# A change to a kernel

A Trainium2 kernel in raw Bass. Each change is traced through the code before it is run; then its result is given, and at the end why.

## The inputs

From the reference program:

~~~python
kernel_name = 'mk_adaln_d1_jaxref_r4_f00bca'
_drawn_inputs = setup_inputs
def setup_inputs(seed: int=0):
    np.random.seed(seed)
    _w = jnp.asarray
    def _L0_attn_setup():
        import jax, jax.numpy as jnp
        import numpy as np
        EPS = 1e-08
        def _combine(c1, c2):
            a1, b1 = c1
            a2, b2 = c2
            return (a1 * a2, a2 * b1 + b2)
        key = jax.random.key(seed)
        ks = jax.random.split(key, 5)
        B, S, D = (4, 512, 256)
        H = 2 * D
        x = jax.random.normal(ks[0], (B, S, D), dtype=jnp.float32)
        rms_scale = jnp.ones((D,), dtype=jnp.float32)
        split_scale = jax.random.uniform(ks[1], (D,), dtype=jnp.float32)
        W_K = jax.random.normal(ks[2], (D, H), dtype=jnp.float32) * D ** (-0.5)
        W_ugg = jax.random.normal(ks[3], (D, 3 * H), dtype=jnp.float32) * D ** (-0.5)
        W_out = jax.random.normal(ks[4], (H, D), dtype=jnp.float32) * H ** (-0.5)
        return {'x': x, 'rms_scale': rms_scale, 'split_scale': split_scale, 'W_K': W_K, 'W_ugg': W_ugg, 'W_out': W_out}
    _L0_attn_in = _L0_attn_setup()
    def _L0_ffn_setup():
        import jax, jax.numpy as jnp
        import numpy as np
        N_EMBED = 256
        FFN_HIDDEN = 1024
        NUM_EXPERTS = 8
        TOP_K = 2
        key = jax.random.key(seed)
        ks = jax.random.split(key, 8)
        d, f, E = (N_EMBED, FFN_HIDDEN, NUM_EXPERTS)
        s_d = 1.0 / np.sqrt(d)
        s_f = 1.0 / np.sqrt(f)
        return {'x': jax.random.normal(ks[0], (2, 512, d), dtype=jnp.float32), 'Wg': jax.random.uniform(ks[1], (d, E), jnp.float32, -s_d, s_d), 'bg': jax.random.uniform(ks[2], (E,), jnp.float32, -s_d, s_d), 'W1': jax.random.uniform(ks[3], (E, d, f), jnp.float32, -s_d, s_d), 'b1': jax.random.uniform(ks[4], (E, f), jnp.float32, -s_d, s_d), 'W2': jax.random.uniform(ks[5], (E, f, d), jnp.float32, -s_f, s_f), 'b2': jax.random.uniform(ks[6], (E, d), jnp.float32, -s_f, s_f)}
    _L0_ffn_in = _L0_ffn_setup()
    _L0_c = _w((lambda *s: np.random.randn(*s).astype(np.float32) * 0.05)(4, 256))
    _L0_wmod = _w((lambda *s: np.random.randn(*s).astype(np.float32) * 0.05)(256, 6 * 256) * 256 ** (-0.5))
    _d = {'L0_attn_x': _L0_attn_in['x'], 'L0_attn_rms_scale': _L0_attn_in['rms_scale'], 'L0_attn_split_scale': _L0_attn_in['split_scale'], 'L0_attn_W_K': _L0_attn_in['W_K'], 'L0_attn_W_ugg': _L0_attn_in['W_ugg'], 'L0_attn_W_out': _L0_attn_in['W_out'], 'L0_ffn_Wg': _L0_ffn_in['Wg'], 'L0_ffn_bg': _L0_ffn_in['bg'], 'L0_ffn_W1': _L0_ffn_in['W1'], 'L0_ffn_b1': _L0_ffn_in['b1'], 'L0_ffn_W2': _L0_ffn_in['W2'], 'L0_ffn_b2': _L0_ffn_in['b2'], 'L0_c': _L0_c, 'L0_wmod': _L0_wmod}
    _x0 = _d['L0_attn_x']
    _d['L0_attn_x'] = jax.random.normal(jax.random.fold_in(jax.random.key(seed), 1), (4, 1024, 256), dtype=_x0.dtype)
    del _x0
    return _d
def setup_inputs(seed=0):
    import zlib
    import numpy as np
    out = dict(_drawn_inputs(seed))
    spreads = {'L0_attn_rms_scale': (1.0, 0.6)}
    factors = {'L0_attn_split_scale': 4.433,
     'L0_attn_W_K': 8.0,
     'L0_ffn_bg': 8.0,
     'L0_ffn_b1': 25.42,
     'L0_ffn_b2': 8.0}
    for name, (base, spread) in spreads.items():
        noise = np.random.default_rng([zlib.crc32(name.encode()), seed]).standard_normal(out[name].shape)
        drawn = base * np.exp(spread * noise) if base else spread * noise
        out[name] = jnp.asarray(drawn.astype(out[name].dtype))
    for name, factor in factors.items():
        out[name] = (out[name] * factor).astype(out[name].dtype)
    return out
~~~

## The kernel

This version passes the check below. Parts that the changes do not touch are left out, as marked.

~~~python
from contextlib import ExitStack
import concourse.bass as bass
from concourse import mybir
F32 = mybir.dt.float32
F32R = mybir.dt.float32r
BF16 = mybir.dt.bfloat16
I32 = mybir.dt.int32
ALU = mybir.AluOpType
ACT = mybir.ActivationFunctionType
AX = mybir.AxisListType.X
D = 256
H = 512
E = 8
# ... lines 14 to 16 left out
TE = 256
MW = 8
DW = D + MW
NG = 8
NB = 4
TOK = NG * T
CAP = TOK
MAGIC = 0x5F3759DF
NE0, NE = 5, 8
SPARE = E * CAP + E * 256
SENT = 16 * 8
KINDS = (("k_ready", 0), ("in_gated", 2), ("scanned", 1), ("o_gated", 3))
X_LOADED = ("x_loaded0", "x_loaded1", "x_loaded2")
SEMAPHORES = (
    "x_loaded0", "x_loaded1", "x_loaded2", "wk_loaded", "wugg_loaded", "wout_loaded", "wmod_loaded", "wmod2_loaded",
    "vec_loaded", "gate_loaded", "b2_loaded0", "b2_loaded1", "const_made", "iota_made", "vec_turned", "vec_copied", "c_sigmoid",
    "c_silu", "scale_made", "mod_made", "mod0_copied", "mod_copied", "mod_guarded", "mod_written", "mod_loaded0",
    "mod_loaded1", "mod_loaded2", "zero_made", "pads_zeroed", "w_high", "w_low", "wout_gated",
    "x_stats", "x_scaled", "h_ready", "h_squared", "rms_ready", "xn_ready", "xn_turned", "xn_high", "xn_low",
    "hx_ready", "main_done", "in_gated", "k_ready", "out_gated", "u_gated", "w_ready", "scanned",
    "o_gated", "projected", "x2_ready", "x2_stored0", "x2_stored1",
    "x2_summed", "x2_mean", "x2_squared", "x2_stats", "x2_scaled", "x2_scaled_last", "h2_ready", "h2_ready_last", "h2_turned", "h2t_copied", "logits_done",
# ... lines 39 to 45 stand in the diff
def build(nc, x, rms, split, W_K, W_ugg, W_out, Wg, bg, W1, b1, W2, b2, c, wmod, out):
    x_rows = x.rearrange("b s d -> (b s) d")
    out_rows = out.rearrange("b s d -> (b s) d")
    Xd = nc.dram_tensor("disp_x", (SPARE + 128, DW), F32, kind="Internal").ap()
    Xm = Xd.rearrange("r (q c) -> (r q) c", c=MW)
    modd = nc.dram_tensor("mod_rows", (NB, 6 * D), F32, kind="Internal").ap()
    def rows(t, g):
        return t[g * T:(g + 1) * T, :].rearrange("(j p) d -> p j d", p=128)
    with ExitStack() as ctx:
        def sb(stack, name, shape, dt=F32):
            return stack.enter_context(nc.sbuf_tensor(name, shape, dt))
        h2all = sb(ctx, "h2all", [128, 4 * NG, DW])
        wraw0 = sb(ctx, "wraw", [128, 4096])
        mb = sb(ctx, "mb", [128, 3, 6 * D])
        x2b = sb(ctx, "x2b", [128, 2, 4, D])
        ident = sb(ctx, "ident", [128, 128])
        upper = sb(ctx, "upper", [128, 128], BF16)
        ones = sb(ctx, "ones", [128, 128], BF16)
        zcol = sb(ctx, "zcol", [128, 1])
# ... lines 65 to 109 left out
        tp = [ctx.enter_context(nc.psum_tensor(f"tp{i}", [128, 512], F32)) for i in range(2)]
        mm = [ctx.enter_context(nc.psum_tensor(f"mm{i}", [128, 512], F32)) for i in range(4)]
# ... lines 112 to 117 left out
        nom = sb(ctx, "nom", [128, 2])
# ... lines 119 to 137 left out
        fh = sb(ctx, "fh", [128, 2, TE], F32R)
        fl = sb(ctx, "fl", [128, 2, TE], F32R)
        gbr = sb(ctx, "gbr", [128, 2, D])
        with ExitStack() as mixing:
            WH = sb(mixing, "WH", [128, 2, 2048], F32R)
            WL = sb(mixing, "WL", [128, 2, 2048], F32R)
            xh[1] = sb(mixing, "xh1", [128, 2, T], F32R)
            xl[1] = sb(mixing, "xl1", [128, 2, T], F32R)
            xb[1] = sb(mixing, "xb1", [128, 4, D])
            hb[2] = sb(mixing, "hb2", [128, 4, D])
            ob = sb(mixing, "ob", [128, T])
            og = sb(mixing, "og", [128, 2, T])
            sqk = sb(mixing, "sqk", [128, 4, D])
            wog[1] = sb(mixing, "wog1", [128, 4, D])
            hb[3] = sb(mixing, "hb3", [128, 4, D])
            kb = sb(mixing, "kb", [128, 4, T + 1])
            sgi = sb(mixing, "sgi", [128, 2, T])
            cy = sb(mixing, "cy", [128, 4])
        SH[1] = sb(ctx, "SH1", [128, 4096], F32R)
        SL[1] = sb(ctx, "SL1", [128, 4096], F32R)
        hl = sb(ctx, "hl", [128, NF, TE], F32R)
# ... lines 159 to 164 stand in the diff
        mtmp = x2f[0:NB, 6 * D:8 * D].rearrange("p (a d) -> p a d", a=2)
        h2f = h2all[:, :, :].rearrange("p a d -> p (a d)")
        wmod_sb = h2f[:, 0:12 * D].rearrange("p (c n) -> p c n", c=2)
        zfill = h2all[:, 31, :]
        wraw = [wraw0[:, :], h2f[:, 0:4096]]
        wat = wraw[0].rearrange("p (c n) -> p c n", c=2)
        em8 = iof[:, 0:32].rearrange("p (j e) -> p j e", j=4)
        ebase = iof[:, 32:64].rearrange("p (j e) -> p j e", j=4)
        thr = iof[:, 64:176].rearrange("p (e m) -> p e m", e=E)
        tq = iof[:, 176:178]
        nom0 = iof[:, 178:180]
        p32 = iof[:, 196:204].rearrange("p (h i) -> p h i", h=2)
        fills = iof[:, 204:207]
        rowsT = tp[0][:, :].rearrange("p (k t) -> p k t", k=2)
        dump = iof[:, 180:196].rearrange("p (j e) -> p j e", j=2)
        S = {name: ctx.enter_context(nc.semaphore("s_" + name)) for name in SEMAPHORES}
        own = {"dve_a": 0, "dve_b": 0, "dve_c": 0, "act_own": 0, "pool_own": 0}
        def past(e, name, n):
            if n > 0:
# ... lines 184 to 222 left out
        def split_high(e, n, q):
# ... lines 224 to 226 left out
            done = S["split_high1" if q < 4 else "split_high2"]
            if q < 4 and n >= 2:
                e.tensor_copy(SH[n % 2][:, r], wraw[n % 2][:, r]).then_inc(done, 1)
            else:
                e.activation(SH[n % 2][:, r], wraw[n % 2][:, r], ACT.Copy).then_inc(done, 1)
        def split_low(e, n, q):
            r = slice(q * 512, (q + 1) * 512)
            e.wait_ge(S["split_high1" if q < 4 else "split_high2"], 4 * n + q % 4 + 1)
            e.tensor_tensor(SL[n % 2][:, r], wraw[n % 2][:, r], SH[n % 2][:, r].bitcast(F32), ALU.subtract)\
                .then_inc(S["split_low1" if q < 4 else "split_low2"], 1)
        def split_done(e, n):
            e.wait_ge(S["split_low1"], 4 * (n + 1))
            e.wait_ge(S["split_low2"], 4 * (n + 1))
        def counts_of(e):
            rs = [e.alloc_register(f"counts{h}") for h in range(2)]
            for h in range(2):
                e.reg_load(rs[h], kpk[0:1, h:h + 1])
            return rs
        def count_of(e, rs, n):
            k, half = (e.alloc_register(f"{name}{n}") for name in ("tiles", "half"))
            e.reg_alu(half, rs[n // (E // 2)], 5 * (n % (E // 2)), ALU.logical_shift_right)
            e.reg_alu(k, half, 1, ALU.logical_shift_right)
            e.reg_alu(k, k, 15, ALU.bitwise_and)
            e.reg_alu(half, half, 1, ALU.bitwise_and)
# ... lines 251 to 260 stand in the diff
        def counter(e, engine, names):
            now = dict.fromkeys(names, 0)
            rl = {}
            def grow(name, by):
                if rl:
                    e.reg_add(rl[name], rl[name], by)
                else:
                    now[name] += by
            def due(name, by=0):
                if by:
                    grow(name, by)
                if rl:
                    e.wait_ge(S[name], rl[name])
                    if engine in ("pool", "sp"):
                        e.sem_inc(S["tick_" + engine], 1)
                elif now[name]:
                    e.wait_ge(S[name], now[name])
            def to_registers():
                for name in names:
                    r = e.alloc_register(f"{engine}_{name}")
                    e.reg_mov(r, now[name])
                    rl[name] = r
            return due, grow, to_registers
# ... lines 284 to 287 left out
        def sp_program(e):
            def load_w1(n):
                raw = wraw[n % 2]
                e.dma_start(raw[:, 0:2048].rearrange("p (c n) -> p c n", c=2),
                            W1[n].rearrange("(c p) n -> p c n", p=128)).then_inc(S[f"raw_loaded{n % 2}"], 16)
            def load_w2(n):
                raw = wraw[n % 2]
# ... lines 295 to 320 left out
            for n in range(E):
                e.dma_start(Xd[n * CAP:n * CAP + 128, :], zfill).then_inc(S["pads_zeroed"], 16)
# ... lines 323 to 328 left out
            load_w1(0)
# ... lines 330 to 333 left out
            for g in range(NG):
# ... lines 335 to 340 left out
                if g == NG - 1:
                    e.wait_ge(S["sent0"], 4 * SENT)
                    load_w1(1)
# ... lines 344 to 346 left out
            r_pos, r_at, r_last, r_end, r_spare = (e.alloc_register("sp_" + k) for k in ("pos", "at", "last", "end", "spare"))
            r_late = [e.alloc_register("sp_late0"), e.alloc_register("sp_late1")]
            due, grow, to_registers = counter(e, "sp", ("rows_turned", "meta_copied"))
            def rows_at(n):
                e.reg_alu(r_at, r_pos, r_last, ALU.min)
                e.reg_add(r_at, r_at, n * CAP)
                e.reg_add(r_pos, r_pos, 128)
                return Xd[bass.ds(e.snap(r_at, min_val=0, max_val=E * CAP - 128), 128), :]
            def early_rows():
                e.reg_alu(r_at, r_pos, r_last, ALU.min)
                e.reg_alu(r_at, r_at, r_spare, ALU.max)
                e.reg_add(r_pos, r_pos, 128)
                return Xd[bass.ds(e.snap(r_at, min_val=0, max_val=SPARE), 128), :]
            def load(n):
                for j in range(2):
                    e.dma_start(xin[:, j, :], rows_at(n)).then_inc(S["rows_loaded"], 16)
            def early_load():
                for j in range(2):
                    e.dma_start(xin[:, j, :], early_rows()).then_inc(S["rows_loaded"], 16)
            def bound(q):
                e.reg_load(r_end, boundi[0:1, q:q + 1])
                e.reg_add(r_last, r_end, -128)
                e.reg_alu(r_spare, r_last, 31, ALU.arith_shift_right)
                e.reg_alu(r_spare, r_spare, SPARE, ALU.bitwise_and)
            e.reg_mov(r_pos, 0)
            e.wait_ge(S["first_bound"], 1)
            bound(0)
            e.wait_ge(S["sent0"], 4 * SENT)
            e.wait_ge(S["sent4"], SENT)
            e.wait_ge(S["pads_sent0"], 32)
            e.wait_ge(S["main_done"], 16 * (NG - 1))
            early_load()
            store_x2(NG - 1)
            for i in range(1, NE):
                e.reg_alu(r_pos, r_pos, r_end, ALU.min)
                due("rows_turned", 1)
                due("meta_copied", 1)
                if i == 3:
                    e.wait_ge(S["second_bound"], 1)
                    e.wait_ge(S["sent5"], SENT)
                    bound(1)
                if i == NE0:
                    e.reg_mov(r_late[0], r_pos)
                    bound(2)
                    e.reg_add(r_end, r_end, CAP)
# ... lines 392 to 401 stand in the diff
                    e.wait_ge(S["x2_stored0"], 16 * (NG // 2))
                    e.wait_ge(S["x2_stored1"], 16 * (NG // 2))
                    e.dma_start(b2b[:, 1:E, :].rearrange("p e d -> p (e d)"),
                                b2[1:E, :].rearrange("e d -> (e d)").partition_broadcast(128)).then_inc(S["b2_loaded1"], 16)
            e.reg_alu(r_pos, r_pos, r_end, ALU.min)
            e.reg_add(r_late[1], r_pos, -CAP)
            e.reg_mov(r_pos, r_late[0])
            e.wait_ge(S["counts_ready"], 1)
            e.reg_load(r_last, nmint[0:1, 0:1])
            e.wait_ge(S["sent6"], 2 * SENT)
            e.wait_ge(S["counts_ready"], 2)
            ks = counts_of(e)
            to_registers()
            for n in range(E):
                if n == 1:
                    e.wait_ge(S["pads_done"], 1)
                if n:
                    e.reg_load(r_last, nmint[0:1, n:n + 1])
                    e.reg_mov(r_pos, r_late[1] if n == 1 else 0)
                def tile(first, parts):
# ... lines 422 to 430 stand in the diff
                if n and n + 2 < E:
                    load_w2(n + 2)
            due("rows_turned", 1)
            due("meta_copied", 1)
            for j in range(2):
                e.dma_start(xin[:, j, :], Xd[0:128, :]).then_inc(S["rows_loaded"], 16)
        def pool_program(e):
            e.memset(ident[:, :], 0.0).then_inc(S["const_made"], 1)
            e.memset(upper[:, :], 1.0).then_inc(S["const_made"], 1)
            e.memset(ones[:, :], 1.0).then_inc(S["const_made"], 1)
            e.memset(zcol[:, :], 0.0).then_inc(S["const_made"], 1)
            e.wait_ge(S["const_made"], 4)
            e.affine_select(out=ident[:, :], in_=ident[:, :], compare_op=ALU.not_equal, fill=1.0, base=0,
                            pattern=[[-1, 128]], channel_multiplier=1).then_inc(S["const_made"], 1)
            e.affine_select(out=upper[:, :], in_=upper[:, :], compare_op=ALU.is_gt, fill=0.0, base=0,
                            pattern=[[1, 128]], channel_multiplier=-1).then_inc(S["const_made"], 1)
            e.memset(csum[:, :], 0.0).then_inc(S["const_made"], 1)
            e.memset(zfill, 0.0).then_inc(S["zero_made"], 1)
            e.iota(ioi[:, 0:32].rearrange("p (j e) -> p j e", j=4), [[0, 4], [1, E]], base=-8,
                   channel_multiplier=0).then_inc(S["iota_made"], 1)
            e.iota(ioi[:, 32:64].rearrange("p (j e) -> p j e", j=4), [[0, 4], [CAP, E]], base=0,
                   channel_multiplier=0).then_inc(S["iota_made"], 1)
            e.iota(ioi[:, 64:176].rearrange("p (e m) -> p e m", e=E), [[0, E], [TE, 14]], base=2 * TE,
                   channel_multiplier=0).then_inc(S["iota_made"], 1)
            e.iota(ioi[:, 176:178], [[128, 2]], base=-127, channel_multiplier=1).then_inc(S["iota_made"], 1)
            e.iota(ioi[:, 180:196].rearrange("p (j e) -> p j e", j=2), [[128, 2], [256, E]], base=E * CAP,
                   channel_multiplier=1).then_inc(S["iota_made"], 1)
            for i in range(E // 2):
                e.memset(p32[:, :, i], float(32 ** i)).then_inc(S["iota_made"], 1)
            e.iota(ioi[:, 178:180], [[128, 2]], base=0, channel_multiplier=0).then_inc(S["iota_made"], 1)
            for i in range(3):
                e.memset(iof[:, 204 + i:205 + i], float((i + 1) * TE)).then_inc(S["iota_made"], 1)
            e.memset(bounds[:, 0:1], 0.0).then_inc(S["iota_made"], 1)
            e.memset(bounds[:, 6:7], float(CAP)).then_inc(S["iota_made"], 1)
# ... lines 465 to 520 left out
            def ln2_modulate_half(half):
                g = NG - 1
                b = g // 2
                e.wait_ge(S["x2_scaled_last"], half + 1)
                hv = h2all[:, 4 * g + 2 * half:4 * g + 2 * half + 2, 0:D]
                link(e, e.tensor_tensor(hv, hv, bc(mod(b, 4), 2), ALU.mult), "pool_own")
                e.tensor_tensor(hv, hv, bc(mod(b, 3), 2), ALU.add).then_inc(S["h2_ready_last"], 1)
            def send(g, half):
# ... lines 529 to 533 left out
                for j in range(4 * g + 2 * half, 4 * g + 2 * half + 2):
# ... lines 535 to 565 left out
            due, grow, to_registers = counter(e, "pool", ("y_ready", "meta_copied", "y_sent0", "y_sent1", "gb_loaded"))
# ... lines 567 to 581 left out
            def add_second():
                due("y_sent0", 16)
                add(1)
                grow("y_sent1", 16)
# ... lines 586 to 606 left out
            with e.If_ne(r_few, 0):
# ... lines 608 to 613 left out
            to_registers()
            for n in range(E):
                def tile(first, parts):
                    if first and n + 1 < E:
                        e.wait_ge(S["split_low1"], 4 * (n + 2))
                        e.wait_ge(S["split_low2"], 4 * (n + 1) + 1)
                        for q in range(5, 8):
                            split_low(e, n + 1, q)
                    add_first()
                    if parts == 2:
                        due("y_ready", 1)
                    gather()
                    if parts == 2:
                        add_second()
                    else:
                        grow("y_sent0", 16)
                if n:
                    tile(True, 2)
                more_tiles(e, ks, n, tile)
            due("gb_loaded", 32)
# ... lines 634 to 640 stand in the diff
                e.wait_ge(S["scale_made"], 1)
                e.activation(WH[:, k, cols], wat[:, k, cols], ACT.Copy, scale=sv[:, k:k + 1]).then_inc(S["w_high"], 1)
            def mod_rows(n):
                e.wait_ge(S["mod_made"], n + 3)
                e.activation(modr[:, n * 512:(n + 1) * 512], mm[n][0:NB, :], ACT.Copy).then_inc(S["mod_copied"], 1)
            def ln1_scale(g):
                e.wait_ge(S["x_stats"], g + 1)
                past(e, "x2_ready", g - 3)
                for j in range(4):
                    i = e.activation(hb[g % 4][:, j, :], xb[g % 3][:, j, :], ACT.Identity,
                                     scale=rsn[:, g % 2, 0, j:j + 1], bias=rsn[:, g % 2, 1, j:j + 1])
                i.then_inc(S["x_scaled"], 1)
            def ln1_square(g):
                e.wait_ge(S["h_ready"], g + 1)
                past(e, "rms_ready", g - 1)
                past(e, "h_squared", g)
                for j in range(4):
                    i = e.activation(sqj[:, j, :], hb[g % 4][:, j, :], ACT.Square, accum_out=ss[:, g % 2, j:j + 1])
                i.then_inc(S["h_squared"], 1)
            def ln1_xn(g):
                e.wait_ge(S["rms_ready"], g + 1)
                past(e, "xn_turned", 2 * g)
                for j in range(4):
                    i = e.activation(xnb[:, j, :], hb[g % 4][:, j, :], ACT.Copy, scale=rin[:, g % 2, j:j + 1])
                i.then_inc(S["xn_ready"], 1)
            def xn_high(g):
                for k in range(2):
                    e.wait_ge(S["xn_turned"], 2 * g + k + 1)
                    past(e, "main_done", 16 * (g - 1))
                    e.activation(xh[g % 2][:, k, :], tp[k][:, :], ACT.Copy).then_inc(S["xn_high"], 1)
            def gates_in(g, hc):
# ... lines 672 to 674 left out
                link(e, e.activation(kb[:, hc, 0:1], kb[:, hc, T:T + 1] if g % 2 else zcol[:, :], ACT.Copy), "act_own")
                e.wait_ge(S["main_done"], 4 * n + 1)
                e.activation(kb[:, hc, 1:T + 1], mm[0][:, :], ACT.Sigmoid).then_inc(S["k_ready"], 1)
                e.wait_ge(S["main_done"], 4 * n + 2)
                past(e, "u_gated", n - 1)
                e.activation(sgi[:, n % 2, :], mm[1][:, :], ACT.Sigmoid).then_inc(S["in_gated"], 1)
            def gate_out(g, hc):
                n = 4 * g + hc
                e.wait_ge(S["main_done"], 4 * n + 4)
                e.activation(mm[3][:, :], mm[3][:, :], ACT.Sigmoid).then_inc(S["out_gated"], 1)
# ... lines 685 to 699 left out
            def ln2_scale_half(half):
                g = NG - 1
                e.wait_ge(S["x2_stats"], NG)
                for j in range(2 * half, 2 * half + 2):
# ... lines 704 to 706 left out
                if half:
                    e.sem_inc(S["x2_scaled"], 1)
            def h2t_copy(g):
                past(e, "logits_done", g)
                for k in range(2):
                    e.wait_ge(S["h2_turned"], 2 * g + k + 1)
                    e.activation(h2T[:, k, :], tp[k][:, :], ACT.Copy).then_inc(S["h2t_copied"], 1)
            def h2t_copy_half(g, half):
                past(e, "logits_done", g)
                e.wait_ge(S["h2_turned"], 2 * g + half + 1)
                e.activation(h2T[:, :, half * 256:(half + 1) * 256], tp[1][:, :].rearrange("p (k t) -> p k t", k=2), ACT.Copy)\
                    .then_inc(S["h2t_copied"], 1)
            def gate_sigmoid(g):
                e.wait_ge(S["gate_diff"], g + 1)
                past(e, "weights_ready", g)
                if g < NG - 2:
                    e.activation(sgw[:, :, :], exw[:, :, :], ACT.Sigmoid).then_inc(S["gate_sigmoid"], 1)
                else:
                    e.activation(sgw[:, :, :], exw[:, :, :], ACT.Tanh, scale=0.5).then_inc(S["gate_sigmoid"], 1)
# ... lines 726 to 731 stand in the diff
            e.activation(vT[:, :], tp[0][:, 0:76], ACT.Copy).then_inc(S["vec_copied"], 1)
            e.wait_ge(S["vec_copied"], 1)
            e.activation(sgc[:, :], vT[:, 68:76], ACT.Sigmoid).then_inc(S["c_sigmoid"], 1)
            ln1_scale(0)
            weights_high(0, 0)
            weights_high(0, 1)
            mod_rows(0)
            ln1_square(0)
            weights_high(1, 0)
            weights_high(1, 1)
            ln1_xn(0)
            mod_rows(1)
            mod_rows(2)
            xn_high(0)
            for g in range(NG):
                gates_in(g, 0)
                if g >= 2:
                    h2t_copy(g - 2)
                gate_out(g, 0)
# ... lines 751 to 792 left out
            def gelu(n, f, parts):
                c_ = slice(0, 128 * parts)
                due("layer1_done", 1)
                due("layer2_done", 1)
                bias = vT[:, n * NF + f:n * NF + f + 1]
                e.activation(hh[:, f, c_], mm[f % 4][:, c_], ACT.Gelu_apprx_tanh, bias=bias)
                e.activation(mm[f % 4][:, c_], mm[f % 4][:, c_], ACT.Gelu_apprx_tanh, bias=bias)\
# ... lines 800 to 816 left out
                    if i == 1 and f == 2:
                        gate_sigmoid(g - 1)
                    if i == 1 and f == 6:
                        h2t_copy_half(g, 0)
                    if i == 2 and f == 0:
                        h2t_copy_half(g, 1)
                    if i == 3 and f == 0:
                        gate_sigmoid(g)
                    if i == 1 and f in (4, 5):
                        split_high(e, 1, f)
                    if i == 2 and f in (2, 4):
                        split_high(e, 1, 5 + f // 2)
                    if i == 2 and f == 6:
                        split_high(e, 1, 0)
                    if i == 3 and f in (2, 4, 6):
                        split_high(e, 1, f // 2)
                high_rows()
            e.wait_ge(S["counts_ready"], 2)
            ks = counts_of(e)
# ... lines 836 to 841 stand in the diff
                            split_high(e, n + 1, f)
                    high_rows()
                if n:
# ... lines 845 to 851 stand in the diff
                e.wait_ge(S["w_low"], 4)
                if n == 0:
                    e.wait_ge(S["mod_copied"], 3)
                    e.wait_ge(S["mod0_copied"], 2)
                for q in range(2 * part, 2 * part + 2):
                    emptied, kind = KINDS[q]
                    past(e, emptied, n)
                    c0 = kind * H + hc * 128
                    for k in range(2):
                        for t, (a, b) in enumerate(((WH, xh), (WH, xl), (WL, xh))):
                            i = e.matmul(mm[q][:, :], a[:, k, c0:c0 + 128], b[g % 2][:, k, :],
                                         start=(k == 0 and t == 0), stop=(k == 1 and t == 2))
                    i.then_inc(S["main_done"], 1)
            def main(g, hc):
                main_part(g, hc, 0)
                main_part(g, hc, 1)
            def turn_xn(g):
                e.wait_ge(S["xn_ready"], g + 1)
                e.wait_ge(S["vec_copied"], 1)
# ... lines 871 to 896 left out
            def turn_h2_half(g, half):
                if g == NG - 1:
                    e.wait_ge(S["h2_ready_last"], half + 1)
# ... lines 900 to 902 left out
                e.wait_ge(S["h2t_copied"], 2 * g + half)
                for k in range(2):
                    for j in range(2):
                        i = e.transpose(tp[1][:, k * 256 + j * 128:k * 256 + (j + 1) * 128],
                                        h2all[:, 4 * g + 2 * half + j, k * 128:(k + 1) * 128], ident[:, :])
# ... lines 908 to 928 left out
                if g in (NG - 3, NG - 2):
                    i = e.matmul(at_base(g), ones[:, :], csum[:, :], start=True, stop=True, skip_group_check=True)
                if g == NG - 1:
                    for j in range(4):
                        e.matmul(at_totals(), ones[:, :], selb[:, j, :], start=(j == 0), stop=False, skip_group_check=True)
                    i = e.matmul(at_totals(), ones[:, :], csum[:, :], start=False, stop=True, skip_group_check=True)
                i.then_inc(S["ranked"], 1)
            def turn():
                due("rows_loaded", 32)
                for k in range(2):
                    for j in range(2):
                        i = e.transpose(rowsT[:, k, j * 128:(j + 1) * 128], xin[:, j, k * 128:(k + 1) * 128], ident[:, :])
                i.then_inc(S["rows_turned"], 1)
            def layer1(n, f):
                w1h, w1l = (t[n % 2][:, 0:2048].rearrange("p (c n) -> p c n", c=2) for t in (SH, SL))
                if f >= 4:
                    due("hidden_low", 1)
                for k in range(2):
                    for t, (a, b) in enumerate(((w1h, fh), (w1h, fl), (w1l, fh))):
# ... lines 948 to 953 stand in the diff
                    due("hidden_low", 1)
                for j in range(parts):
                    for t, (a, b) in enumerate(((hh, w2h), (hh, w2l), (hl, w2h))):
                        i = e.matmul(yb[0][:, j * D:(j + 1) * D], a[:, f, j * 128:(j + 1) * 128], b[:, f, :],
                                     start=(f == 0 and j == 0 and t == 0), stop=(f == NF - 1 and t == 2),
                                     skip_group_check=True)
                i.then_inc(S["layer2_done"], 1)
            e.wait_ge(S["const_made"], 6)
            e.wait_ge(S["vec_loaded"], 64)
            e.transpose(tp[0][:, 0:76], vrow[:, :], ident[0:76, 0:76]).then_inc(S["vec_turned"], 1)
            e.wait_ge(S["c_silu"], 1)
            e.wait_ge(S["wmod_loaded"], 16)
            for to, c0 in ((mm[3], D), (yb[0], 0)):
                for k in range(2):
                    i = e.matmul(to[:, 0:D], scT[:, k, 0:1].to_broadcast([128, 128]), wmod_sb[:, k, c0:c0 + D],
                                 start=(k == 0), stop=(k == 1))
                i.then_inc(S["mod_made"], 1)
            for n in range(3):
                if n == 1:
                    e.wait_ge(S["wmod2_loaded"], 16)
                for k in range(2):
                    i = e.matmul(mm[n][0:NB, :], scT[:, k, :], wmod_sb[:, k, n * 512:(n + 1) * 512],
# ... lines 976 to 1005 left out
            e.sem_inc(S["layer2_done"], NF)
            e.wait_ge(S["split_low1"], 4)
            for i in range(NE):
                n = early(i)
                if i == NE0:
                    split_done(e, 1)
                due("rows_low", 1)
                for f in range(NF):
# ... lines 1014 to 1016 left out
                    layer1(n, f)
# ... lines 1018 to 1022 left out
                    if i == 0 and f == 4:
                        e.wait_ge(S["split_low2"], 4)
# ... lines 1025 to 1029 left out
                    if i == 2 and f == 0:
                        turn_h2_half(g, 1)
                    if i == 2 and f == 2:
                        logits(g)
                    if i == 3 and f == 0:
                        rank(g)
                    if f >= 4:
                        if f == 4 and i:
                            due("y_taken", 1)
                        layer2(n, f - 4, 2)
                layer2(n, NF - 4, 2)
                turn()
                for f in range(NF - 3, NF):
                    layer2(n, f, 2)
            e.wait_ge(S["counts_ready"], 2)
            ks = counts_of(e)
            to_registers()
            for n in range(E):
                if n:
# ... lines 1049 to 1057 stand in the diff
                            layer2(n, f - lag, parts)
                    layer2(n, NF - lag, parts)
                    turn()
                    for f in range(NF - lag + 1, NF):
                        layer2(n, f, parts)
                if n:
                    tile(True, 2)
                more_tiles(e, ks, n, tile)
        def dve_program(e):
            due, grow, to_registers = counter(e, "dve", ("gelu_done", "rows_high", "layer2_done", "y_taken", "y_sent0", "y_sent1",
                                                         "rows_loaded", "gb_loaded", "dve_d"))
            def rsqrt(v, y, a):
                yield from lk(e, e.tensor_scalar(a.bitcast(I32), v.bitcast(I32), 1, None, ALU.logical_shift_right), "dve_a")
                yield from lk(e, e.tensor_scalar(y.bitcast(I32), a.bitcast(I32), -1, MAGIC, ALU.mult, ALU.add), "dve_a")
                for _ in range(3):
                    yield from lk(e, e.tensor_tensor(a, y, y, ALU.mult), "dve_a")
                    yield from lk(e, e.scalar_tensor_tensor(a, a, -0.5, v, ALU.mult, ALU.mult), "dve_a")
                    yield from lk(e, e.scalar_tensor_tensor(y, a, 1.5, y, ALU.add, ALU.mult), "dve_a")
            def moments(src, q, y, free, free_n, ready):
# ... lines 1077 to 1123 left out
            def low_rows():
                due("rows_high", 1)
                e.tensor_tensor(fl[:, :, :], rowsT, fh[:, :, :].bitcast(F32), ALU.subtract).then_inc(S["rows_low"], 1)
            def columns():
                due("rows_loaded", 32)
                e.tensor_reduce(xm[:, :, :], xin[:, :, D:DW].unsqueeze(3), AX, ALU.max).then_inc(S["meta_copied"], 1)
            def recur(g, hc):
# ... lines 1131 to 1133 left out
                e.tensor_tensor(mm[2][:, :], mm[2][:, :], sgi[:, n % 2, :], ALU.mult).then_inc(S["u_gated"], 1)
                e.wait_ge(S["k_ready"], n + 1)
                e.wait_ge(S["u_gated"], n + 1)
                e.scalar_tensor_tensor(mm[2][:, :], kb[:, hc, 1:T + 1], 1.0, mm[2][:, :], ALU.subtract, ALU.mult)\
                    .then_inc(S["w_ready"], 1)
                e.wait_ge(S["w_ready"], n + 1)
                e.tensor_tensor_scan(ob[:, :], kb[:, hc, 0:T], mm[2][:, :], cy[:, hc:hc + 1] if g % 2 else 0.0,
# ... lines 1141 to 1144 left out
                e.tensor_tensor(og[:, n % 2, :], ob[:, :], mm[3][:, :], ALU.mult).then_inc(S["o_gated"], 1)
# ... lines 1146 to 1169 left out
            def top2(g):
# ... lines 1171 to 1175 left out
                def first(src, mx, to):
# ... lines 1177 to 1183 left out
                yield from first(Lg[:, :, :], m1, sel1)
                yield from lk(e, e.scalar_tensor_tensor(rt[:, 1, :, :], sel1, -3e38, Lg[:, :, :], ALU.mult, ALU.add), "dve_b")
                yield from lk(e, e.tensor_reduce(m2, rt[:, 1, :, :], AX, ALU.max), "dve_b")
                yield from first(rt[:, 1, :, :], m2, sel2)
# ... lines 1188 to 1209 left out
            def place(g):
# ... lines 1211 to 1228 left out
                if g == NG - 2:
# ... lines 1230 to 1233 left out
                    e.tensor_scalar(bounds[:, 7:10], fills, base[:, 1, 1:2], float(CAP), ALU.min, ALU.add)
# ... lines 1235 to 1248 left out
            def pads_go(n0, n1):
# ... lines 1250 to 1254 left out
                e.tensor_scalar(prei[:, :, n0:n1], t, float(DW // MW), float(D // MW), ALU.mult, ALU.add)\
# ... lines 1256 to 1276 left out
            def tile_counts():
                e.tensor_scalar(less[:, 0:1], bounds[:, 5:6], float(TE), None, ALU.subtract)
                yield
                yield from lk(e, e.tensor_scalar(less[:, 1:2], bounds[:, 9:10], float(CAP), None, ALU.subtract), "dve_a")
# ... lines 1281 to 1291 left out
            e.tensor_scalar(mb[:, 0, D:2 * D], mm[3][:, 0:D], 1.0, None, ALU.add).then_inc(S["mod0_copied"], 1)
# ... lines 1293 to 1341 left out
            def hidden(f, parts):
                w_ = slice(0, 128 * parts)
                due("gelu_done", 1)
                e.tensor_tensor(hl[:, f, w_], mm[f % 4][:, w_], hh[:, f, w_].bitcast(F32), ALU.subtract)\
                    .then_inc(S["hidden_low"], 1)
            def row_weights(f, end, following):
                if f in range(1, 6):
                    due("dve_d", 1)
                if f == 0:
                    mark(e.tensor_tensor(a, at, nom[:, :].unsqueeze(2).to_broadcast([128, 2, 2]), ALU.is_ge))
                if f == 1:
                    mark(e.scalar_tensor_tensor(b, at, end, a, ALU.is_lt, ALU.mult))
                if f == 2:
                    mark(e.tensor_tensor(c_, b, xm[:, :, 0:2], ALU.mult))
                if f == 3:
                    mark(e.tensor_reduce(wB[:, :], c_, AX, ALU.add))
                if f == 4:
                    mark(following())
                if f == 5:
                    mark(e.tensor_reduce(tokn[:, :], xm[:, :, 4].bitcast(I32).unsqueeze(2), AX, ALU.max))
            def result(b2row, parts, fresh):
                due("layer2_done", NF)
                e.tensor_tensor(ytmp[:, 0:parts, :], yb[0][:, 0:parts * D].rearrange("p (j d) -> p j d", j=parts),
                                bc(b2row, parts), ALU.add).then_inc(S["y_taken"], 1)
                due("y_taken", 1)
                for j in range(parts):
# ... lines 1368 to 1374 left out
            grow("layer2_done", NF)
            mark(e.tensor_tensor(nom[:, :], nom0, bounds[:, 0:1].to_broadcast([128, 2]), ALU.add))
# ... lines 1377 to 1382 left out
            for i in range(NE):
# ... lines 1384 to 1387 left out
                for f in range(NF):
                    hidden(f, 2)
                    row_weights(f, bounds[:, q:q + 1], lambda: e.tensor_tensor(
                        nom[:, :], nom0, bounds[:, following:following + 1].to_broadcast([128, 2]), ALU.add))
# ... lines 1392 to 1421 left out
                due("dve_d", 1)
                low_rows()
                due("gb_loaded", 32)
                columns()
                if i == 0:
                    weave(choice)
                    some(4, spread)
                if i == 2:
                    weave(second)
                result(b2b[:, 1, :] if early(i) else b2e[:, :], 2, i == 0)
            ks = counts_of(e)
            to_registers()
            for n in range(E):
                if n == 1:
                    mark(e.tensor_tensor(nom[:, :], nom0, bounds[:, 9:10].to_broadcast([128, 2]), ALU.add))
                    due("dve_d", 1)
                elif n:
                    mark(e.tensor_scalar(nom[:, :], nom0, float(n * CAP), None, ALU.add))
                    due("dve_d", 1)
# ... lines 1441 to 1447 stand in the diff
                            if f in range(1, 6):
                                split_low(e, n + 1, f - 1)
                    due("dve_d", 1)
                    low_rows()
                    due("gb_loaded", 32)
                    columns()
                    result(b2b[:, n, :] if n else b2e[:, :], parts, False)
                if n:
                    tile(True, 2)
                more_tiles(e, ks, n, tile)
        block = ctx.enter_context(nc.Block())
        @block.sync
        def _(e):
            sp_program(e)
        @block.gpsimd
        def _(e):
            pool_program(e)
        @block.scalar
        def _(e):
# ... lines 1467 to 1489 left out
~~~

## The check

Each version is built for the chip and then run in the instruction-level simulator with its race detector on. The run must end, and the outputs must be finite and agree with the reference within bounds. A version can fail by a data race, a semaphore race, a deadlock, NaN or inf, wrong values, a read of memory that it has not written, or a refusal by the build. The simulator fills memory that was never written with NaN and refuses most reads of bytes that still belong to an earlier tile.

## Change 1, to the kernel above

~~~diff
--- before.py
+++ after.py
@@ -39,7 +39,7 @@
     "chosen", "ranked", "ranks_read", "places_ready", "sent0", "sent4", "sent5", "sent6", "counted", "first_bound", "second_bound",
     "total_counted", "counts_ready", "gate_diff", "gate_sigmoid", "weights_ready", "pad_places", "pads_sent0",
     "pads_sent1", "few_ready", "pads_done", "meta_made", "meta_copied", "gb_loaded", "tick_pool", "tick_sp",
-    "raw_loaded0", "raw_loaded1", "split_high1", "split_high2", "split_low1", "split_low2", "rows_loaded",
+    "rows_raw", "raw_loaded0", "raw_loaded1", "split_high1", "split_high2", "split_low1", "split_low2", "rows_loaded",
     "rows_turned", "rows_high", "rows_low", "layer1_done", "gelu_done", "hidden_low", "layer2_done", "y_taken",
     "y_ready", "y_sent0", "y_sent1", "dve_a", "dve_b", "dve_c", "dve_d", "act_own", "pool_own",
 )
@@ -159,6 +159,7 @@
         hh = sb(ctx, "hh", [128, NF, TE], F32R)
         ysb = sb(ctx, "ysb", [128, 2, D])
         ytmp = sb(ctx, "ytmp", [128, 2, D])
+        fr = sb(ctx, "fr", [128, 2, 128])
         x2f = x2b[:, :, :, :].rearrange("p a j d -> p (a j d)")
         b2b = x2f.rearrange("p (e d) -> p e d", e=E)
         modr = x2f[0:NB, 0:6 * D]
@@ -251,10 +252,10 @@
             return e.snap(k, min_val=1, max_val=CAP // TE - 1), half
         def more_tiles(e, rs, n, tile):
             k, half = count_of(e, rs, n)
+            with e.If_ne(half, 0):
+                tile(False, 1)
             with e.Fori(0, k):
                 tile(False, 2)
-            with e.If_ne(half, 0):
-                tile(False, 1)
         def tiles(e, rs, n, tile):
             tile(True, 2)
             more_tiles(e, rs, n, tile)
@@ -392,10 +393,8 @@
                     e.reg_add(r_last, r_last, CAP)
                     e.reg_mov(r_pos, CAP)
                 early_load()
-                if i == 2:
+                if i == 3:
                     split_done(e, 0)
-                    load_w1(2)
-                if i == 3:
                     load_w2(2)
                 if i == 4:
                     e.wait_ge(S["x2_scaled"], NG)
@@ -422,9 +421,11 @@
                     due("rows_turned", 1)
                     due("meta_copied", 1)
                     load(n)
-                    if first and n + 2 < E:
-                        split_done(e, n)
-                        load_w1(n + 2)
+                    if parts == 1:
+                        e.reg_add(r_pos, r_pos, -128)
+                    if first and n + 1 < E:
+                        split_done(e, n - 1)
+                        load_w1(n + 1)
                 if n:
                     tile(True, 2)
                 more_tiles(e, ks, n, tile)
@@ -634,7 +635,7 @@
             due("y_sent0")
             due("y_sent1")
         def act_program(e):
-            due, grow, to_registers = counter(e, "act", ("layer1_done", "layer2_done", "rows_turned"))
+            due, grow, to_registers = counter(e, "act", ("layer1_done", "layer2_done", "rows_turned", "rows_low"))
             def weights_high(part, k):
                 cols = kinds_of(part)
                 e.wait_ge(S[("wk_loaded", "wugg_loaded")[part]], 16)
@@ -726,6 +727,7 @@
             def high_rows():
                 due("rows_turned", 1)
                 e.activation(fh[:, :, :], rowsT, ACT.Copy).then_inc(S["rows_high"], 1)
+                grow("rows_low", 1)
             e.wait_ge(S["const_made"], 4)
             e.activation(gl[:, :], zcol[:, :], ACT.Sigmoid)
             e.wait_ge(S["vec_turned"], 1)
@@ -836,6 +838,9 @@
             to_registers()
             for n in range(E):
                 def tile(first, parts):
+                    if parts == 1:
+                        due("rows_low")
+                        e.activation(fr[:, :, :], rowsT[:, :, 0:128], ACT.Copy).then_inc(S["rows_raw"], 1)
                     for f in range(NF):
                         gelu(n, f, parts)
                         if first and n + 1 < E and f >= 4:
@@ -845,7 +850,7 @@
                     tile(True, 2)
                 more_tiles(e, ks, n, tile)
         def pe_program(e):
-            due, grow, to_registers = counter(e, "pe", ("hidden_low", "y_taken", "rows_loaded", "rows_low"))
+            due, grow, to_registers = counter(e, "pe", ("hidden_low", "y_taken", "rows_loaded", "rows_low", "rows_raw"))
             def main_part(g, hc, part):
                 n = 4 * g + hc
                 e.wait_ge(S["xn_low"], 2 * g + 2)
@@ -948,6 +953,13 @@
                         i = e.matmul(mm[f % 4][:, 0:TE], a[:, k, f * 128:(f + 1) * 128], b[:, k, :],
                                      start=(k == 0 and t == 0), stop=(k == 1 and t == 2))
                 i.then_inc(S["layer1_done"], 1)
+            def layer1_half(n, f):
+                w1 = wraw[n % 2][:, 0:2048].rearrange("p (c n) -> p c n", c=2)
+                if f >= 4:
+                    due("hidden_low", 1)
+                for k in range(2):
+                    i = e.matmul(mm[f % 4][:, 0:128], w1[:, k, f * 128:(f + 1) * 128], fr[:, k, :], start=(k == 0), stop=(k == 1))
+                i.then_inc(S["layer1_done"], 1)
             def layer2(n, f, parts):
                 w2h, w2l = (t[n % 2][:, 2048:4096].rearrange("p (c n) -> p c n", c=NF) for t in (SH, SL))
                 if f >= 4:
@@ -1049,9 +1061,14 @@
                     split_done(e, n)
                 def tile(first, parts):
                     due("rows_low", 1)
+                    if parts == 1:
+                        due("rows_raw", 1)
                     lag = 4 if parts == 2 else 6
                     for f in range(NF):
-                        layer1(n, f)
+                        if parts == 2:
+                            layer1(n, f)
+                        else:
+                            layer1_half(n, f)
                         if f == lag:
                             due("y_taken", 1)
                         if f >= lag:
@@ -1441,7 +1458,7 @@
                 def tile(first, parts):
                     for f in range(NF):
                         hidden(f, parts)
-                        row_weights(f, float((n + 1) * CAP), lambda: e.tensor_scalar(nom[:, :], nom[:, :], float(TE), None, ALU.add))
+                        row_weights(f, float((n + 1) * CAP), lambda: e.tensor_scalar(nom[:, :], nom[:, :], float(128 * parts), None, ALU.add))
                         if first and n + 1 < E:
                             if f < 4:
                                 split_high(e, n + 1, f)
~~~

### Trace

1. The diff, hunk by hunk.
- Semaphores: adds `rows_raw`.
- SBUF: adds `fr`, [128, 2, 128] fp32, allocated in `ctx` after the `mixing` stack closes.
- `more_tiles`: the half tile moves before the `Fori` of full tiles, on all five engines.
- SP early loop: `load_w1(2)` is removed; `split_done(e, 0)` moves to `i == 3`, before `load_w2(2)`.
- SP tile: `r_pos` steps back 128 for a half tile; the first tile waits `split_done(e, n - 1)` and loads W1 of expert `n + 1` instead of `n + 2`.
- ACT counter gains `rows_low`; `high_rows` grows it by 1.
- ACT tile: a half tile waits `rows_low`, copies `rowsT[:, :, 0:128]` (bank `tp[0]`) into `fr`, increments `rows_raw`.
- PE counter gains `rows_raw`; `layer1_half` reads `wraw[n % 2][:, 0:2048]` and `fr`, writes `mm[f % 4][:, 0:128]`.
- PE tile: a half tile waits `rows_raw` and calls `layer1_half`.
- DVE: `nom` advances by `128 * parts` instead of `TE`.

2. Operands. Both matmul inputs are plain fp32 in SBUF, [128, 128] each, and the output is 128 fp32 columns of one bank with `start=(k == 0)`. The ACT copy reads PSUM and writes SBUF, which ScalarE may do. `fr` costs 2 × 128 × 4 = 1024 bytes per partition. Many allocations are left out, so no total can be formed. `fr` is written only by the new copy, and PE reads it only after `due("rows_raw", 1)`.

3. Does the new copy collide on `tp[0]`? PE writes it in `turn()`, ACT reads it in `high_rows`, DVE reads it in `low_rows` after `due("rows_high", 1)` and increments `rows_low`. ACT grows its `rows_low` count once per `high_rows`, so after m calls `due("rows_low")` waits for the m-th `low_rows`. That closes ACT against DVE. The next `turn()` in the half tile comes after `due("rows_raw", 1)` on PE, and that increment sits on the copy itself. The previous half tile's PE reads of `fr` precede it through `layer1_done`, which ACT waits on in every `gelu`. No conflict on `tp[0]` or `fr`.

4. Deadlock on that wait? In tile t, DVE runs `low_rows` after its `hidden` calls, which need the gelus ACT has already issued, and `due("dve_d", 1)` on its own queue. Nothing there needs ACT's next tile. PE already waits for the same `rows_low` value at the top of the tile. The wait can be met.

5. Row positions. SP loads 2 × 128 rows per tile, so `r_pos` rises 256; a half tile nets 128, matching `nom += 128 * parts`. The SP trip count runs in step with the data tiles: `NE` early loads feed the `NE` early tiles, the SP load in tile (n, t) feeds compute tile (n, t), and the trailing dummy load of `Xd[0:128, :]` feeds the last `turn()`. With expert n having one half and k = 2: positions 0, 256, 384, 640, end 896; before the change 0, 256, 512, 768, end 896. Same coverage. The half tile's second load (rows 384 to 511) is read again by the next tile and is unused, since `result` and `layer2` run over `parts` = 1. How the masks treat clamped rows depends partly on lines left out.

6. Who writes `wraw[n % 2][:, 0:2048]`, and when? SP tile (n, first) now loads W1[n + 1] into slot (n + 1) % 2. For n = 1: `split_done(e, 0)`, then W1[2] into slot 0. For n = 6: W1[7] into slot 1. For n = 7 nothing. W2[n + 2] still goes to columns 2048 and up of slot n % 2 after expert n's loop. The counts on `raw_loaded0` stay 16 per load, in the order W2[2], W1[2], W2[4], W1[4]; `split_high`'s wait is left out. `load_w2(3)` follows expert 1's tiles, and PE starts expert 1 only after `split_done(e, 1)`, so the split of slot 1 is complete. For W2[n + 2], the lost `split_done(e, n)` is replaced by PE's `split_done(e, n)`, reached through `due("rows_turned", 1)` in a later SP tile of expert n; with k at least 1, such a tile exists for n ≥ 1.

7. Expert 0's half tile. The loop order is: expert 0's half and full tiles, then expert 1's first tile. PE tile t calls `turn()` for tile t + 1, which consumes SP's load for t + 1. SP's tile t + 1 waits `due("rows_turned", 1)` for the turn made in PE tile t − 1, the one that empties `xin` of tile t's rows. So SP in tile t + 1 knows only that PE has reached the turn within tile t − 1.

8. Apply that to slot 0. `layer1_half(0, f)` reads slot 0 in tile h. With k ≥ 1 full tiles after it, expert 1's first tile is h + k + 1. SP there waits for the turn in PE tile h + k − 1. For k = 1 that is tile h itself. In tile h the order is all eight `layer1_half` calls, `layer2(n, NF - lag, parts)`, then `turn()`. The Trainium skill, "TensorE: Matmul & The Clock Gate", states that matmuls start and end in program order and that a transpose is a matmul, so `rows_turned` on the last transpose follows all reads of `wraw`. The load of W1[n + 2]'s slot is then ordered after the half tile. This holds for k ≥ 1, middle and last experts alike.

9. Can k be 0? `e.snap(k, min_val=1, max_val=CAP // TE - 1)` declares at least 1, and `thr` starts at `2 * TE`. The lines of `tile_counts` that form k are left out. Were no full tile to follow the half tile, SP would wait only for tile h − 1, and the DMA would race the reads. The printed bound excludes that.

10. Is W1[n] present and visible to PE? It was loaded at SP tile (n − 1, first), read by `split_low` after `split_high`, and PE passed `split_done(e, n)`. For expert 0, `load_w1(0)` fills `wraw0`, which no longer gets W1[2] at `i == 2`; PE waited `split_low1` ≥ 4. For expert 1, `wraw[1]` aliases `h2f[:, 0:4096]`, loaded after `sent0` and split before `i == NE0`. Both hold the right weights.

11. Is the later W1 load too late? Compute tile (n, first) splits expert n + 1: DVE `split_high` at f < 4 needs W1[n + 1]. SP issues it in its tile (n, first), after a turn from two tiles back, `meta_copied`, and `split_done(e, n - 1)`, all finished earlier. DVE's stall holds back `hidden`, but SP needs none of it. No cycle. Does the load overwrite W1[n − 1] during its split? `split_done(e, n - 1)` closes that.

12. Other neighbours. `mm[f % 4]` reuse keeps the `hidden_low` wait for f ≥ 4, as in `layer1`; for f < 4 the `rows_low` wait follows all of DVE's earlier `hidden` calls in queue order. In Pool's tile a half tile skips `add_second` and grows `y_sent0`; the per-tile counts pair by `parts`, and a half tile was already followed by a full tile of the next expert. `add_first`, `gather` and the tail of `result` are left out. `rows_raw` rises once per half tile on ACT and is waited once on PE, under the same `half` register value. A plain fp32 matmul replaces the three-term split and should be as accurate.

13. Weighing. No certain fault appears in the printed lines. The riskiest new access is `layer1_half`'s read of `wraw[n % 2]` against the DMA of W1[n + 2]; it is closed by SP's `due("rows_turned", 1)` together with `min_val=1` on k and the half tile now coming first. Remaining risk lies in SBUF space for `fr` and in row masking in omitted lines. The forecast is a pass.

Verdict before the run: it passes the check (chance of passing: 66 in 100).

### Result

The version failed with a data race.

~~~text
RaceCondition: Single-core race (core 0)
WRITE(wraw) without proper synchronization with prior op READ(wraw) which is Pool instruction #204, but this WRITE is only synchronized with Pool instructions through #145. The current op is SDMA packets on HWDGE queue of SP (qSPDynamicHW) engines 0,1,2,3,4,5,6,7,8,9,10,11,12,13,14,15 (#88 on engine 0).
Prior Instruction I-1883 :  PL TensorTensor wait:S[s_split_high2]>=10 out=[dt.float32r@SL0_set+2560:[[4096, 128], [1, 512]]] in=[dt.float32@wraw_set+2560:[[4096, 128], [1, 512]], dt.float32@SH0_set+2560:[[4096, 128], [1, 512]]] op=AluOpType.subtract  update:S[s_split_low2]++1
Current Instruction I-616 :  SP DMACopy out=[dt.float32@wraw_set+2048:[[4096, 128], [256, 8], [1, 256]]] in=[dt.float32@in_L0_ffn_W2_set+1048576:[[256, 128], [32768, 8], [1, 256]]] queue=qSPDynamicHW mode=Copy oob_is_err=True cce_op=AluOpType.bypass single_packet=False ant_dge_precooked=True  update:S[s_raw_loaded0]+=16
~~~

## Trying a fix

The message: SP's DMA of W2 from offset 1048576 = 4 × 1024 × 256, `load_w2(4)`, overwrites `wraw0` from column 2048 while Pool's `split_low(e, 2, 5)` (wait 10 = 4·2 + 1 + 1) reads columns 2560 to 3071. SP is ordered with Pool only through #145, not #204. Step 6 claimed that a later tile's `due("rows_turned", 1)` replaces the lost wait. It lags two tiles: expert 2's second SP tile learns of a turn in expert 1's last tile, before PE's `split_done(e, 2)`. Only a third tile would help, and k = 1 without a half has two. The change to `split_done(e, n - 1)` set this off. The repair must order every W2 load after all of expert n's splits; waiting directly before it keeps the W1 load's own wait untouched.

~~~diff
--- before.py
+++ after.py
@@ -431,4 +431,5 @@
                 more_tiles(e, ks, n, tile)
                 if n and n + 2 < E:
+                    split_done(e, n)
                     load_w2(n + 2)
             due("rows_turned", 1)
~~~

Both `split_low` semaphores at 4(n + 1) cover DVE's and Pool's reads of slot n % 2, and the high splits before them, for n from 1 to 5. Those splits run in expert n - 1's last group of work and need nothing that SP sends later, so no deadlock arises. Remaining risks: the left-out `raw_loaded` threshold with W2 now ahead of W1, and the half tile's reads of `wraw` at k = 1. The latter is closed by its turn, so a pass is likely. Chance of passing: 83 in 100.

The patched version passed the check.

The race on `wraw` is gone, and the run shows no second fault; the patched version was not run on a chip. The patch cures the fault: the wait names the readers' own counts. It gives up no part of the change and only the unsafe early start of the W2 load. The forecast's "expert n - 1's last group of work" is false: expert n's splits run in expert n − 1's first tile, or in the early tiles for n = 1.

## Why change 1 failed

The rule comes from the Trainium skill, "Trainium Architecture — The Big Picture": engines are ordered only by semaphores. In the passing kernel, `split_done(e, n)` in SP's first tile of expert n also covered the later `load_w2(n + 2)`.

An early DMA would put W2[4] into the subtraction and `SL0` would be wrong. Whether a chip lets it come early is not run.

The trace in hindsight. Step 6 reached the place and closed it wrongly: "with k at least 1, such a tile exists for n ≥ 1". It assumed that any later SP tile waits for a turn made inside expert n.

Step 7 states the true lag, and `min_val=1` does not promise the third tile that it calls for. For n = 1 the conclusion holds for another reason: PE has already passed `split_done(e, 1)` at `i == NE0`. Step 8 applied the lag to W1 only; step 6 was never corrected, so step 13's "No certain fault" rested on it. The trace named no second fault, and the patched version showed none.

To carry over. When a wait is moved or its count lowered, list every later access issued by that engine that it also covered, not only the DMA beside it. Where another engine's wait is claimed as the substitute, count the pipeline lag at the smallest trip count that the code allows.
